# Deformable convolution, gated-FFN attention and a recurrent cell over image tokens

A Trainium2 kernel in raw Bass, and a series of changes to it. Each change is traced through the code, then its result is given.

The kernel runs one instruction stream per engine and orders them only with semaphores. A first phase normalises the input, computes nine deformable-convolution taps for each of four images as matmuls, layer-normalises the result and builds keys and values. A second phase walks global steps `g` in `EVERY`: each step in `0 <= g < LAST` advances a recurrent cell by one token, and attention and feed-forward work for chunk `m` of 32 tokens is placed beside it at offsets `o` from -2, where `o` = 0 lies 38 steps before the chunk's first cell step. The eight PSUM banks are renamed between phases, and in the second phase `b_ig` and `b_o` hold gate sums while `fill` writes dummy matmuls into `b_fill`. Finished chunks go through the two slots of `OUT` and are stored by the sync engine, which counts them on `stored`.

## The inputs

The reference program's inputs, by name, type and shape:

~~~text
x: float32 [4, 16, 16, 64]
L0_conv_offset_w: float32 [3, 3, 64, 27]
L0_conv_offset_b: float32 [1, 1, 1, 27]
L0_conv_dcn_weight: float32 [64, 64, 3, 3]
L1_attn_w_qkv: float32 [768, 64]
L1_attn_w_out: float32 [64, 256]
L1_attn_b_out: float32 [64]
L1_attn_w1: float32 [256, 64]
L1_attn_wv: float32 [256, 64]
L1_attn_w2: float32 [64, 256]
L1_attn_ln1_g: float32 [64]
L1_attn_ln1_b: float32 [64]
L1_attn_ln2_g: float32 [64]
L1_attn_ln2_b: float32 [64]
L1_ffn_U_i: float32 [64, 64]
L1_ffn_V_i: float32 [64, 64]
L1_ffn_b_i: float32 [64]
L1_ffn_U_f: float32 [64, 64]
L1_ffn_V_f: float32 [64, 64]
L1_ffn_b_f: float32 [64]
L1_ffn_U_c: float32 [64, 64]
L1_ffn_V_c: float32 [64, 64]
L1_ffn_b_c: float32 [64]
L1_ffn_U_o: float32 [64, 64]
L1_ffn_V_o: float32 [64, 64]
L1_ffn_b_o: float32 [64]
~~~

## The kernel

This version passes the check below.

~~~python
from contextlib import ExitStack
import numpy as np
import concourse.bass as bass
from concourse import mybir
F32 = mybir.dt.float32
BF16 = mybir.dt.bfloat16
ALU = mybir.AluOpType
ACT = mybir.ActivationFunctionType
AX = mybir.AxisListType
P = 128
B, SIDE, C = 4, 16, 64
N = SIDE * SIDE
TAPS = 9
OFFS = 3 * TAPS
HALVES = N // P
HEADS, HD = 8, 32
HG = HEADS * HD // P
HPG = HEADS // HG
DFF = 256
FT = DFF // P
TT = 32
NT = N // TT
STEPS = TT
CHUNK = 16
LEAD = 38
OUT_LAG = 2
GN_EPS = LN_EPS = 1e-5
STEP_COLS = 1800
K_ID, K_PAIR, K_MASK, K_BASE, K_GRID = 0, 128, 256, 260, 296
K_END = 312
CW_OW, CW_DW = 0, TAPS * 2 * OFFS
CW_OB = CW_DW + TAPS * C
CW_END = CW_OB + 1
AW_QKV, AW_OUT, AW_W1, AW_WV = 0, 768, 768 + HG * C, 768 + HG * C + DFF
AW_W2 = AW_WV + DFF
AW_BO = AW_W2 + FT * C
AW_END = AW_BO + 1
LW_V, LW_U, LW_END = 0, 3 * C, 6 * C
VEC_BO, VEC_G1, VEC_B1, VEC_G2, VEC_B2 = range(5)
def hybrid_kernel(nc, x_fm2, x_fm, conv_w, attn_w, lstm_w, vecs, consts, out):
    ctx = ExitStack()
    with ctx:
        def sb(name, shape, dt=F32):
            return ctx.enter_context(nc.sbuf_tensor(name, shape, dt))
        def bank(name):
            return ctx.enter_context(nc.psum_tensor(name, [P, 512], F32))
        def sem(name):
            return ctx.enter_context(nc.semaphore(name))
        X2 = sb("X2", [P, 2, N])
        X = sb("X", [C, B, N])
        CW = sb("CW", [P, CW_END])
        AW = sb("AW", [P, AW_END])
        LW = sb("LW", [C + 1, LW_END])
        VEC = sb("VEC", [P, 5, C])
        K = sb("K", [P, K_END])
        ident = K[:, K_ID:K_ID + P]
        pair = K[:, K_PAIR:K_PAIR + P]
        head_mask = K[:, K_MASK:K_MASK + HPG]
        base = K[:, K_BASE:K_BASE + 36].rearrange("p (h k d) -> p h k d", h=2, d=2)
        grid = K[:, K_GRID:K_GRID + SIDE]
        OW = CW[:, CW_OW:CW_DW].rearrange("p (t o) -> p t o", t=TAPS)
        DW = CW[:, CW_DW:CW_OB]
        OB = CW[0:2 * OFFS, CW_OB:CW_OB + 1]
        gstat = sb("gstat", [P, 2, 6])
        gmv = sb("gmv", [P, 2, 2])
        gsq = sb("gsq", [P, 2, 1])
        gme = sb("gme", [P, 2, 2])
        gvar = sb("gvar", [P, 2, 1])
        grs = sb("grs", [P, 2, 1])
        XN = sb("XN", [P, 2, SIDE + 2, SIDE + 2])
        XC = sb("XC", [P, 2, N])
        OM = sb("OM", [2 * OFFS, 2, N])
        POS = sb("POS", [P, 2, B, TAPS, HALVES])
        MK = sb("MK", [P, B, TAPS, HALVES])
        HAT = sb("HAT", [P, 2, B, TAPS, HALVES, SIDE])
        A = sb("A", [P, 4, HALVES, N])
        AT = sb("AT", [P, 4, 2, HALVES, P])
        Z = sb("Z", [P, 2, B, TAPS, C])
        T0F = sb("T0F", [C, NT, B, TT])
        T0 = sb("T0", [P, NT, C])
        st0 = sb("st0", [P, NT, 6])
        mv0 = sb("mv0", [P, NT, 2])
        rs0 = sb("rs0", [P, NT, 1])
        Y = sb("Y", [P, NT, C])
        YB = sb("YB", [P, NT, C])
        TB = sb("TB", [P, NT, C])
        YF = sb("YF", [C, B, N])
        KF = sb("KF", [P, HG, B, N])
        V = sb("V", [P, B, HALVES, HEADS * HD])
        QB = sb("QB", [P, HG, B, HPG, TT])
        nmax = sb("nmax", [P, 2])
        rsum = sb("rsum", [P, 2])
        rinv = sb("rinv", [P, 2])
        E = sb("E", [P, 2, N])
        ET = sb("ET", [P, 2, HALVES, P])
        O = sb("O", [P, HG, B, TT])
        AY = sb("AY", [C, P])
        R1 = sb("R1", [P, C])
        R2 = sb("R2", [P, C])
        X1 = sb("X1", [P, C])
        GE = sb("GE", [P, FT, P])
        FF = sb("FF", [P, FT, P])
        st = sb("st", [P, 3, 6])
        mv = sb("mv", [P, 3, 2])
        rs = sb("rs", [P, 3, 1])
        half_neg = sb("half_neg", [P, NT])
        T1 = sb("T1", [P, NT, C])
        LN3 = sb("LN3", [P, C])
        XT = sb("XT", [C + 1, NT, B, TT])
        VW = sb("VW", [P, 3, C])
        UW = sb("UW", [C + 1, 3, C])
        H = sb("H", [P, STEPS, B])
        HF = sb("HF", [C, B, TT])
        SA = sb("SA", [C, 2, B, 4])
        CS = sb("CS", [C, B, 4])
        TO = sb("TO", [C, B])
        OUT = sb("OUT", [P, 2, C])
        FB = sb("FB", [P, 512], BF16)
        banks = [bank(f"bank{i}") for i in range(8)]
        b_misc, b_om, b_omt = banks[0], banks[1], banks[2]
        b_z = banks[3:7]
        b_at = banks[1:4]
        b_cv = banks[4:6]
        b_ig, b_o, b_fill, b_s0, b_s1, b_et, b_pv, b_t = banks
        b_s = [b_s0, b_s1]
        b_w = [b_pv, b_t]
        TC = b_o[0:C, 256:256 + B]
        ld_x, ld_x1, ld_cw, ld_aw, ld_lw, ld_k, ld_v, zeroed = (sem(n) for n in (
            "ld_x", "ld_x1", "ld_cw", "ld_aw", "ld_lw", "ld_k", "ld_v", "zeroed"))
        v_link = sem("v_link")
        p_link = sem("p_link")
        gn_sent, gn_avg, gn_var, gn_rs, xn_done, xc_done = (sem(n) for n in (
            "gn_sent", "gn_avg", "gn_var", "gn_rs", "xn_done", "xc_done"))
        om_mm, om_sb, omt_done, mask_act, mask_done, dist, hat_abs, hat_act, hat_done = (sem(n) for n in (
            "om_mm", "om_sb", "omt_done", "mask_act", "mask_done", "dist", "hat_abs", "hat_act", "hat_done"))
        z_mm, z_sb, a_done, at_mm, at_sb, cv_mm, t0f_done = (sem(n) for n in (
            "z_mm", "z_sb", "a_done", "at_mm", "at_sb", "cv_mm", "t0f_done"))
        t0_mm, t0_sb, ln0_mv, ln0_rs, y_done, yt_mm, yf_done, kv_mm, kv_sb, yb_done = (sem(n) for n in (
            "t0_mm", "t0_sb", "ln0_mv", "ln0_rs", "y_done", "yt_mm", "yf_done", "kv_mm", "kv_sb", "yb_done"))
        q_mm, q_done, s_mm, s_max, e_done, e_inv, e_norm, et_mm, et_sb, pv_mm, o_done = (sem(n) for n in (
            "q_mm", "q_done", "s_mm", "s_max", "e_done", "e_inv", "e_norm", "et_mm", "et_sb", "pv_mm", "o_done"))
        y_mm, r_done, ay_done, h_mm, ge_done, ff_done, ff_mm, t_mv, t_rs, t1_done, ln3_done, xt_mm, xt_done = (
            sem(n) for n in ("y_mm", "r_done", "ay_done", "h_mm", "ge_done", "ff_done", "ff_mm", "t_mv",
                             "t_rs", "t1_done", "ln3_done", "xt_mm", "xt_done"))
        t_link = sem("t_link")
        st_done = sem("st_done")
        tp_link = sem("tp_link")
        lw_done, ig_mm, o_mm, gates, o_gate, u_done, cell, tanh_c, h_done = (sem(n) for n in (
            "lw_done", "ig_mm", "o_mm", "gates", "o_gate", "u_done", "cell", "tanh_c", "h_done"))
        hf_done, out_mm, out_add, stored = (sem(n) for n in ("hf_done", "out_mm", "out_add", "stored"))
        block = ctx.enter_context(nc.Block())
        GROUPS = [(b, k) for b in range(B) for k in range(TAPS)]
        UNITS = [(hg, b) for hg in range(HG) for b in range(B)]
        NU = len(UNITS)
        LAST = NT * STEPS
        def start(m):
            return m * STEPS - LEAD
        def at(g):
            return [(m, g - start(m)) for m in range(NT) if -2 <= g - start(m) < LEAD]
        def leaving(g):
            m, o = divmod(g - OUT_LAG, STEPS)
            return m - 1 if o == 0 and 1 <= m <= NT else None
        EVERY = range(start(0) - 2, LAST + 8)
        @block.sync
        def _(sp):
            sp.dma_start(X2[:], x_fm2).then_inc(ld_x, 16)
            sp.dma_start(CW[:], conv_w).then_inc(ld_cw, 16)
            sp.dma_start(AW[:], attn_w).then_inc(ld_aw, 16)
            sp.dma_start(VEC[:], vecs.rearrange("(o v) c -> o v c", o=1).to_broadcast([P, 5, C])).then_inc(ld_v, 16)
            for m in range(NT):
                sp.wait_ge(out_add, m + 1)
                if m >= 1:
                    sp.wait_ge(stored, 16 * B * m)
                for b in range(B):
                    sp.dma_start(out[b, m * TT:(m + 1) * TT, :], OUT[TT * b:TT * (b + 1), m % 2, :]).then_inc(stored, 16)
            sp.wait_ge(stored, NT * 16 * B)
        @block.gpsimd
        def _(pool):
            def link(ins, n=[0]):
                n[0] += 1
                ins.then_inc(p_link, 1)
                pool.wait_ge(p_link, n[0])
            nc.gpsimd.memset(XN[:], 0.0).then_inc(zeroed, 1)
            nc.gpsimd.memset(half_neg[:], -0.5).then_inc(zeroed, 1)
            nc.gpsimd.memset(H[:], 0.0).then_inc(zeroed, 1)
            nc.gpsimd.memset(VW[:], 0.0).then_inc(zeroed, 1)
            nc.gpsimd.memset(XT[:], 1.0).then_inc(zeroed, 1)
            nc.gpsimd.memset(SA[:], 1.0).then_inc(zeroed, 1)
            nc.gpsimd.memset(CS[:], 0.0).then_inc(zeroed, 1)
            nc.gpsimd.memset(FB[:], 0.0).then_inc(zeroed, 1)
            nc.gpsimd.memset(QB[:], 0.0).then_inc(zeroed, 1)
            pool.wait_ge(zeroed, 9)
            nc.gpsimd.memset(SA[:, :, :, 0], 0.0).then_inc(zeroed, 1)
            pool.wait_ge(gn_var, 1)
            link(nc.gpsimd.tensor_scalar(gvar[:], gvar[:], GN_EPS, None, ALU.add))
            nc.gpsimd.tensor_tensor(grs[:, :, 0], gvar[:, :, 0], half_neg[:, 0:2], ALU.pow).then_inc(gn_rs, 1)
            pool.wait_ge(ld_lw, 16)
            for g, s in ((0, 0.5), (1, 1.0), (2, 0.5)):
                nc.gpsimd.tensor_scalar(VW[0:C, g, :], LW[0:C, LW_V + C * g:LW_V + C * (g + 1)], 0.5 * s, None,
                                        ALU.mult).then_inc(lw_done, 1)
                nc.gpsimd.tensor_scalar(UW[:, g, :], LW[:, LW_U + C * g:LW_U + C * (g + 1)], s, None,
                                        ALU.mult).then_inc(lw_done, 1)
            pool.wait_ge(ln0_mv, NT)
            link(nc.gpsimd.tensor_scalar(rs0[:, :, 0], mv0[:, :, 1], LN_EPS, None, ALU.add))
            nc.gpsimd.tensor_tensor(rs0[:, :, 0], rs0[:, :, 0], half_neg[:], ALU.pow).then_inc(ln0_rs, 1)
            pool.wait_ge(ld_v, 16)
            pool.wait_ge(t0_sb, 1)
            nc.gpsimd.tensor_tensor(TB[:], T0[:], VEC[:, VEC_B2:VEC_B2 + 1, :].to_broadcast([P, NT, C]),
                                    ALU.add).then_inc(yb_done, 1)
            pool.wait_ge(y_done, NT)
            nc.gpsimd.tensor_tensor(YB[:], Y[:], VEC[:, VEC_BO:VEC_BO + 1, :].to_broadcast([P, NT, C]),
                                    ALU.add).then_inc(yb_done, 1)
            for g in EVERY:
                for m, o in at(g):
                    if o in (24, 29, 32):
                        j = (24, 29, 32).index(o)
                        i = 3 * m + j + 1
                        pool.wait_ge(t_mv, i)
                        nc.gpsimd.tensor_scalar(rs[:, j, :], mv[:, j, 1:2], LN_EPS, None, ALU.add).then_inc(tp_link, 1)
                        pool.wait_ge(tp_link, i)
                        nc.gpsimd.tensor_tensor(rs[:, j, :], rs[:, j, :], half_neg[:, 0:1], ALU.pow).then_inc(t_rs, 1)
                if g > 0 and g % STEPS == 0 and g <= LAST:
                    m = g // STEPS - 1
                    if m >= 1:
                        pool.wait_ge(out_mm, m)
                    pool.wait_ge(h_done, g)
                    nc.gpsimd.tensor_copy(HF[:, :, 0:STEPS - 1], H[0:C, 1:STEPS, :].rearrange("p s b -> p b s")
                                          ).then_inc(hf_done, 1)
                    nc.gpsimd.tensor_copy(HF[:, :, STEPS - 1], H[0:C, 0, :]).then_inc(hf_done, 1)
        @block.tensor
        def _(pe):
            pe.wait_ge(ld_k, 16)
            pe.wait_ge(gn_sent, 2)
            nc.tensor.matmul(b_misc[:, 0:4], pair, gme[:].rearrange("p j s -> p (j s)"),
                             start=True, stop=True).then_inc(gn_avg, 1)
            pe.wait_ge(ld_cw, 16)
            pe.wait_ge(xn_done, 2)
            for t in range(TAPS):
                dy, dx = t // 3, t % 3
                mm = nc.tensor.matmul(b_om[0:2 * OFFS, :].rearrange("p (j y x) -> p j y x", j=2, y=SIDE), OW[:, t, :],
                                      XN[:, :, dy:dy + SIDE, dx:dx + SIDE], start=(t == 0), stop=(t == TAPS - 1))
            mm.then_inc(om_mm, 1)
            def z(i):
                b, pt = divmod(i, 2)
                r = slice(C * (b % 2), C * (b % 2) + C)
                if i >= 2:
                    pe.wait_ge(z_sb, 2 * (i - 1))
                for m in range(2):
                    nc.tensor.matmul(b_z[2 * (i % 2) + m][:, 0:288],
                                     XC[r, b // 2, P * pt:P * (pt + 1)], DW[r, 288 * m:288 * (m + 1)],
                                     start=True, stop=True).then_inc(z_mm, 1)
            pe.wait_ge(xc_done, 2)
            z(0)
            z(1)
            pe.wait_ge(om_sb, 1)
            for i in range(4):
                j, h = divmod(i, 2)
                mm = nc.tensor.transpose(b_omt[:, 54 * i:54 * (i + 1)], OM[:, j, P * h:P * (h + 1)],
                                         ident[0:54, 0:54])
            mm.then_inc(omt_done, 1)
            for i in range(2, 2 * B):
                z(i)
            def turn(g):
                pe.wait_ge(a_done, g + 1)
                if g == 0:
                    pe.wait_ge(dist, B)
                    pe.wait_ge(z_sb, 4 * B)
                if g >= 3:
                    pe.wait_ge(at_sb, g - 2)
                for pt in range(2):
                    for h in range(HALVES):
                        q = 2 * pt + h
                        mm = nc.tensor.transpose(b_at[g % 3][:, P * q:P * (q + 1)],
                                                 A[:, g % 4, h, P * pt:P * (pt + 1)], ident)
                mm.then_inc(at_mm, 1)
            def gather(g):
                b, k = GROUPS[g]
                pe.wait_ge(at_sb, g + 1)
                if k == 0 and b >= 2:
                    pe.wait_ge(t0f_done, 2 * (b - 1))
                for pt in range(2):
                    mm = nc.tensor.matmul(b_cv[b % 2][C * pt:C * (pt + 1), 0:N], Z[:, pt, b, k, :],
                                          AT[:, g % 4, pt, :, :], start=(k == 0), stop=(k == TAPS - 1))
                mm.then_inc(cv_mm, 1)
            for g in range(len(GROUPS) + 1):
                if g < len(GROUPS):
                    turn(g)
                if g >= 1:
                    gather(g - 1)
            pe.wait_ge(t0f_done, 2 * B)
            for n in range(NT):
                mm = nc.tensor.transpose(b_misc[:, C * n:C * (n + 1)], T0F[:, n, :, :].rearrange("p b t -> p (b t)"), ident[0:C, 0:C])
            mm.then_inc(t0_mm, 1)
            for i in range(2):
                for n in range(4 * i, 4 * i + 4):
                    pe.wait_ge(y_done, n + 1)
                    mm = nc.tensor.transpose(banks[1 + i][0:C, P * (n % 4):P * (n % 4 + 1)], Y[:, n, :], ident)
                mm.then_inc(yt_mm, 1)
            pe.wait_ge(ld_aw, 16)
            pe.wait_ge(yf_done, 2)
            for i in range(4):
                hg, m = divmod(i, 2)
                nc.tensor.matmul(banks[3 + i][:], AW[0:C, AW_QKV + 256 + P * hg:AW_QKV + 256 + P * (hg + 1)],
                                 YF[:, 2 * m:2 * m + 2, :], start=True, stop=True).then_inc(kv_mm, 1)
            for i in range(4):
                if i == 3:
                    pe.wait_ge(kv_sb, 1)
                bk = [banks[7], banks[1], banks[2], banks[3]][i]
                for h in range(HALVES):
                    mm = nc.tensor.matmul(bk[:, 256 * h:256 * (h + 1)], YF[:, i, P * h:P * (h + 1)],
                                          AW[0:C, AW_QKV + 512:AW_QKV + 768], start=True, stop=True)
                mm.then_inc(kv_mm, 1)
            pe.wait_ge(kv_sb, 8)
            def queries(m):
                if m >= 1:
                    pe.wait_ge(et_sb, NU * m)
                for hg in range(HG):
                    mm = nc.tensor.matmul(b_et[:, P * hg:P * (hg + 1)], AW[0:C, AW_QKV + P * hg:AW_QKV + P * (hg + 1)],
                                          YF[:, :, TT * m:TT * (m + 1)], start=True, stop=True)
                mm.then_inc(q_mm, 1)
                return 4 * HG * P
            def scores(m, u):
                hg, b = UNITS[u]
                i = NU * m + u
                if b == 0:
                    pe.wait_ge(q_done, NU * m + HPG * (hg + 1))
                if i >= 2:
                    pe.wait_ge(e_done, i - 1)
                nc.tensor.matmul(b_s[i % 2][:, 0:N], QB[:, hg, b, :, :].rearrange("p h t -> p (h t)"), KF[:, hg, b, :],
                                 start=True, stop=True).then_inc(s_mm, 1)
                return 4 * N
            def turn_probs(m, u):
                i = NU * m + u
                if u == 0:
                    pe.wait_ge(q_done, NU * (m + 1))
                elif i >= 1:
                    pe.wait_ge(et_sb, i)
                pe.wait_ge(e_norm, i + 1)
                for h in range(HALVES):
                    mm = nc.tensor.transpose(b_et[:, P * h:P * (h + 1)], E[:, i % 2, P * h:P * (h + 1)], ident)
                mm.then_inc(et_mm, 1)
                return 4 * P
            def weigh(m, u):
                hg, b = UNITS[u]
                i = NU * m + u
                pe.wait_ge(et_sb, i + 1)
                if u == 0 and m >= 1:
                    pe.wait_ge(o_done, NU * (m - 1) + HPG)
                if u == B and m >= 1:
                    pe.wait_ge(xt_done, m)
                if u == B and m >= 2:
                    pe.wait_ge(out_add, m - 1)
                for h in range(HALVES):
                    mm = nc.tensor.matmul(b_w[hg][:, P * b:P * (b + 1)], V[:, b, h, P * hg:P * (hg + 1)],
                                          ET[:, i % 2, h, :], start=(h == 0), stop=(h == HALVES - 1),
                                          skip_group_check=True)
                mm.then_inc(pv_mm, 1)
                return 4 * HALVES * P
            def project(m):
                pe.wait_ge(o_done, NU * (m + 1))
                for hg in range(HG):
                    nc.tensor.matmul(b_t[:, 0:C], O[:, hg, :, :].rearrange("p b t -> p (b t)"),
                                     AW[:, AW_OUT + C * hg:AW_OUT + C * (hg + 1)], start=(hg == 0), stop=(hg == HG - 1))
                for hg in range(HG):
                    mm = nc.tensor.matmul(b_t[0:C, P:2 * P], AW[:, AW_OUT + C * hg:AW_OUT + C * (hg + 1)],
                                          O[:, hg, :, :], start=(hg == 0), stop=(hg == HG - 1))
                mm.then_inc(y_mm, 1)
                return 4 * HG * 2 * P
            def widen(m):
                pe.wait_ge(ay_done, m + 1)
                pe.wait_ge(r_done, 2 * m + 1)
                for j in range(2 * FT):
                    mm = nc.tensor.matmul(b_t[:, P * j:P * (j + 1)], AW[0:C, AW_W1 + P * j:AW_W1 + P * (j + 1)],
                                          AY[:], start=True, stop=True)
                mm.then_inc(h_mm, 1)
                return 4 * 2 * FT * P
            def narrow(m):
                pe.wait_ge(ff_done, m + 1)
                for j in range(FT):
                    mm = nc.tensor.matmul(b_t[:, 0:C], FF[:, j, :], AW[:, AW_W2 + C * j:AW_W2 + C * (j + 1)],
                                          start=(j == 0), stop=(j == FT - 1))
                mm.then_inc(ff_mm, 1)
                return 4 * FT * P
            def turn_input(m):
                pe.wait_ge(ln3_done, m + 1)
                nc.tensor.transpose(b_t[0:C, 0:P], LN3[:], ident).then_inc(xt_mm, 1)
                return 2 * P
            def turn_states(m):
                pe.wait_ge(hf_done, 2 * (m + 1))
                pe.wait_ge(xt_done, min(m + 2, NT))
                nc.tensor.transpose(b_t[:, 0:C], HF[:].rearrange("p b s -> p (b s)"), ident[0:C, 0:C]).then_inc(out_mm, 1)
                return 2 * P
            def beside(g):
                cols = 0
                for m, o in at(g):
                    if o == -2:
                        cols += queries(m)
                    if o in range(0, 2 * NU, 2):
                        cols += scores(m, o // 2)
                    if o in range(3, 3 + 2 * NU, 2):
                        cols += turn_probs(m, (o - 3) // 2)
                    if o in range(5, 5 + 2 * NU, 2):
                        cols += weigh(m, (o - 5) // 2)
                    if o == 22:
                        cols += project(m)
                    if o == 24:
                        cols += widen(m)
                    if o == 27:
                        cols += narrow(m)
                    if o == 34:
                        cols += turn_input(m)
                if leaving(g) is not None:
                    cols += turn_states(leaving(g))
                return cols
            def preload(s, gate, dst, width, off, first):
                m, c = divmod(s // CHUNK, STEPS // CHUNK)
                o = dst[0:C, 0:CHUNK * width].rearrange("p (s q) -> p s q", q=width)[:, :, off:off + B]
                r = XT[:, m, :, CHUNK * c:CHUNK * (c + 1)].rearrange("p b s -> p s b")
                nc.tensor.matmul(o, UW[:, gate, :], r, start=first, stop=True, skip_group_check=True)
            def preload_ig(s):
                if s >= 1:
                    pe.wait_ge(gates, s)
                pe.wait_ge(xt_done, s // STEPS + 1)
                preload(s, 0, b_ig, 2 * B, 0, True)
                preload(s, 1, b_ig, 2 * B, B, False)
            def fill(cols):
                while cols >= 128:
                    n = min(cols, 512)
                    nc.tensor.matmul(b_fill[:, 0:n], FB[:, 0:P], FB[:, 0:n], start=True, stop=True)
                    cols -= n
            for g in EVERY:
                if g == 0:
                    pe.wait_ge(lw_done, 6)
                    pe.wait_ge(zeroed, 10)
                    preload_ig(0)
                if 0 <= g < LAST:
                    sc = g % CHUNK
                    if g >= 1:
                        pe.wait_ge(h_done, g)
                    for gate in range(2):
                        mm = nc.tensor.matmul(b_ig[0:C, 8 * sc + 4 * gate:8 * sc + 4 * gate + 4], VW[:, gate, :],
                                              H[:, g % STEPS, :], start=False, stop=True, skip_group_check=True)
                    mm.then_inc(ig_mm, 1)
                    if sc == 0:
                        preload(g, 2, b_o, B, 0, True)
                    nc.tensor.matmul(b_o[0:C, 4 * sc:4 * sc + 4], VW[:, 2, :], H[:, g % STEPS, :], start=False,
                                     stop=True, skip_group_check=True).then_inc(o_mm, 1)
                cols = beside(g)
                if 0 <= g < LAST:
                    if (g + 1) % CHUNK == 0 and g + 1 < LAST:
                        fill(STEP_COLS // 3 - cols)
                        preload_ig(g + 1)
                    else:
                        fill(STEP_COLS - cols)
        @block.scalar
        def _(act):
            act.dma_start(K[:], consts).then_inc(ld_k, 16)
            act.dma_start(X[:], x_fm).then_inc(ld_x1, 16)
            act.dma_start(LW[:], lstm_w).then_inc(ld_lw, 16)
            act.wait_ge(gn_rs, 1)
            act.wait_ge(xn_done, 2)
            for j in range(2):
                nc.scalar.copy(XC[:, j, :].rearrange("p (y x) -> p y x", y=SIDE), XN[:, j, 1:SIDE + 1, 1:SIDE + 1]
                               ).then_inc(xc_done, 1)
            def z_out(i):
                b, pt = divmod(i, 2)
                for m in range(2):
                    act.wait_ge(z_mm, 2 * i + m + 1)
                    nc.scalar.copy(Z[:, pt, b, :, :].rearrange("p k f -> p (k f)")[:, 288 * m:288 * (m + 1)],
                                   b_z[2 * (i % 2) + m][:, 0:288]).then_inc(z_sb, 1)
            act.wait_ge(om_mm, 1)
            nc.scalar.activation(OM[:].rearrange("p j q -> p (j q)"), b_om[0:2 * OFFS, :], ACT.Identity, bias=OB
                                 ).then_inc(om_sb, 1)
            z_out(0)
            z_out(1)
            act.wait_ge(omt_done, 1)
            for i in range(4):
                j, h = divmod(i, 2)
                src = b_omt[:, 54 * i:54 * (i + 1)].rearrange("p (b o) -> p b o", b=2)[:, :, 18:27]
                nc.scalar.activation(MK[:, 2 * j:2 * j + 2, :, h], src, ACT.Tanh, scale=0.5).then_inc(mask_act, 1)
            for b in range(B):
                v = HAT[:, :, b, :, :, :].rearrange("p d k h v -> p d (k h v)")
                act.wait_ge(dist, b + 1)
                nc.scalar.activation(v, v, ACT.Abs).then_inc(hat_abs, 1)
                act.wait_ge(hat_abs, b + 1)
                nc.scalar.activation(v, v, ACT.Relu, bias=1.0, scale=-1.0).then_inc(hat_act, 1)
                if b < 3:
                    z_out(2 * b + 2)
                    z_out(2 * b + 3)
            for g in range(len(GROUPS)):
                act.wait_ge(at_mm, g + 1)
                if g >= 4:
                    act.wait_ge(cv_mm, g - 3)
                nc.scalar.copy(AT[:, g % 4, :, :, :].rearrange("p a h q -> p (a h q)"), b_at[g % 3][:]
                               ).then_inc(at_sb, 1)
            act.wait_ge(t0_mm, 1)
            nc.scalar.copy(T0[:].rearrange("p n c -> p (n c)"), b_misc[:]).then_inc(t0_sb, 1)
            for i in range(2):
                act.wait_ge(yt_mm, i + 1)
                nc.scalar.copy(YF[:, :, P * i:P * (i + 1)].rearrange("p b (n t) -> p n b t", n=4),
                               banks[1 + i][0:C, :].rearrange("p (n b t) -> p n b t", n=4, b=B)).then_inc(yf_done, 1)
            for i in range(8):
                act.wait_ge(kv_mm, i + 1)
                if i < 4:
                    hg, m = divmod(i, 2)
                    nc.scalar.copy(KF[:, hg, 2 * m:2 * m + 2, :].rearrange("p b q -> p (b q)"), banks[3 + i][:]
                                   ).then_inc(kv_sb, 1)
                else:
                    bk = [banks[7], banks[1], banks[2], banks[3]][i - 4]
                    nc.scalar.copy(V[:, i - 4, :, :].rearrange("p h d -> p (h d)"), bk[:]).then_inc(kv_sb, 1)
            def blocks(m, hg):
                act.wait_ge(q_mm, m + 1)
                if m >= 1:
                    act.wait_ge(s_mm, NU * m)
                for h in range(HPG):
                    r = slice(HD * h, HD * (h + 1))
                    nc.scalar.mul(QB[r, hg, :, h, :], b_et[r, P * hg:P * (hg + 1)].rearrange("p (b t) -> p b t", b=B),
                                  HD ** -0.5).then_inc(q_done, 1)
            def exponents(m, u):
                i = NU * m + u
                act.wait_ge(s_max, i + 1)
                if i >= 2:
                    act.wait_ge(et_mm, i - 1)
                nc.scalar.activation(E[:, i % 2, :], b_s[i % 2][:, 0:N], ACT.Exp, bias=nmax[:, i % 2:i % 2 + 1],
                                     accum_out=rsum[:, i % 2:i % 2 + 1]).then_inc(e_done, 1)
            def turned(m, u):
                i = NU * m + u
                act.wait_ge(et_mm, i + 1)
                if i >= 2:
                    act.wait_ge(pv_mm, i - 1)
                nc.scalar.copy(ET[:, i % 2, :, :].rearrange("p h q -> p (h q)"), b_et[:, 0:N]).then_inc(et_sb, 1)
            def gelu(m):
                act.wait_ge(h_mm, m + 1)
                nc.scalar.activation(GE[:].rearrange("p j q -> p (j q)"), b_t[:, 0:FT * P], ACT.Gelu).then_inc(ge_done, 1)
            act.wait_ge(zeroed, 10)
            for g in EVERY:
                if 0 <= g < LAST:
                    sc = g % CHUNK
                    act.wait_ge(ig_mm, g + 1)
                    nc.scalar.activation(SA[:, :, :, 2], b_ig[0:C, 8 * sc:8 * sc + 8].rearrange("p (g b) -> p g b", g=2),
                                         ACT.Tanh).then_inc(gates, 1)
                    act.wait_ge(o_mm, g + 1)
                    nc.scalar.activation(TO[:], b_o[0:C, 4 * sc:4 * sc + 4], ACT.Tanh).then_inc(o_gate, 1)
                    act.wait_ge(cell, g + 1)
                    nc.scalar.activation(TC, CS[:, :, 3], ACT.Tanh, scale=0.5).then_inc(tanh_c, 1)
                for m, o in at(g):
                    if o in (-1, 0):
                        blocks(m, o + 1)
                    if o in range(1, 1 + 2 * NU, 2):
                        exponents(m, (o - 1) // 2)
                    if o in range(4, 4 + 2 * NU, 2):
                        turned(m, (o - 4) // 2)
                    if o == 25:
                        gelu(m)
        @block.vector
        def _(dve):
            def link(ins, n=[0]):
                n[0] += 1
                ins.then_inc(v_link, 1)
                dve.wait_ge(v_link, n[0])
            dve.wait_ge(ld_x, 16)
            for j in range(2):
                ins = nc.vector.bn_stats(gstat[:, j, :], X2[:, j, :])
            link(ins)
            for j in range(2):
                ins = nc.vector.bn_aggr(gmv[:, j, :], gstat[:, j, :])
            link(ins)
            nc.vector.tensor_copy(gme[:, :, 0:1], gmv[:, :, 0:1]).then_inc(gn_sent, 1)
            link(nc.vector.tensor_tensor(gsq[:], gmv[:, :, 0:1], gmv[:, :, 0:1], ALU.mult))
            nc.vector.tensor_tensor(gme[:, :, 1:2], gsq[:], gmv[:, :, 1:2], ALU.add).then_inc(gn_sent, 1)
            dve.wait_ge(gn_avg, 1)
            link(nc.vector.tensor_copy(gmv[:].rearrange("p j s -> p (j s)"), b_misc[:, 0:4]))
            link(nc.vector.tensor_tensor(gsq[:], gmv[:, :, 0:1], gmv[:, :, 0:1], ALU.mult))
            nc.vector.tensor_tensor(gvar[:], gmv[:, :, 1:2], gsq[:], ALU.subtract).then_inc(gn_var, 1)
            dve.wait_ge(zeroed, 1)
            dve.wait_ge(gn_rs, 1)
            for j in range(2):
                nc.vector.tensor_scalar(XN[:, j, 1:SIDE + 1, 1:SIDE + 1],
                                        X2[:, j, :].rearrange("p (y x) -> p y x", y=SIDE),
                                        gmv[:, j, 0:1], grs[:, j, :], ALU.subtract, ALU.mult).then_inc(xn_done, 1)
            dve.wait_ge(ld_k, 16)
            dve.wait_ge(omt_done, 1)
            dve.wait_ge(mask_act, 4)
            for i in range(4):
                j, h = divmod(i, 2)
                src = b_omt[:, 54 * i:54 * (i + 1)].rearrange("p (b o) -> p b o", b=2)[:, :, 0:18].rearrange(
                    "p b (k d) -> p b k d", d=2)
                for bb in range(2):
                    ins = nc.vector.tensor_tensor(POS[:, :, 2 * j + bb, :, h].rearrange("p d k -> p k d"),
                                                  src[:, bb], base[:, h], ALU.add)
            link(ins)
            pos = POS[:].rearrange("p d b k h -> p (d b k h)")
            nc.vector.tensor_scalar(MK[:], MK[:], 0.5, 0.5, ALU.mult, ALU.add)
            link(nc.vector.tensor_scalar(pos, pos, 0.0, float(SIDE + 1), ALU.max, ALU.min))
            for b in range(B):
                kh = TAPS * HALVES
                p_b = POS[:, :, b, :, :].rearrange("p d k h -> p d (k h)")
                nc.vector.tensor_tensor(HAT[:, :, b, :, :, :].rearrange("p d k h v -> p d (k h) v"),
                                        p_b[:, :, :, None].to_broadcast([P, 2, kh, SIDE]),
                                        grid[:, None, None, :].to_broadcast([P, 2, kh, SIDE]),
                                        ALU.subtract).then_inc(dist, 1)
            def masked(b):
                dve.wait_ge(hat_act, b + 1)
                v = HAT[:, 0, b, :, :, :].rearrange("p k h v -> p (k h) v")
                m = MK[:, b, :, :].rearrange("p k h -> p (k h)")
                link(nc.vector.tensor_tensor(v, v, m[:, :, None].to_broadcast([P, TAPS * HALVES, SIDE]), ALU.mult))
            def sampled(b):
                dve.wait_ge(cv_mm, TAPS * (b + 1))
                if b == 0:
                    dve.wait_ge(ld_x1, 16)
                low, high = (b_cv[b % 2][C * i:C * (i + 1), 0:N].rearrange("p (n t) -> p n t", t=TT) for i in range(2))
                nc.vector.tensor_tensor(T0F[:, :, b, :], low, X[:, b, :].rearrange("p (n t) -> p n t", t=TT), ALU.add
                                        ).then_inc(t0f_done, 1)
                dve.wait_ge(t0f_done, 2 * b + 1)
                nc.vector.tensor_tensor(T0F[:, :, b, :], high, T0F[:, :, b, :], ALU.add).then_inc(t0f_done, 1)
            for g, (b, k) in enumerate(GROUPS):
                if k == 0:
                    masked(b)
                if g >= 4:
                    dve.wait_ge(at_mm, g - 3)
                sh = [P, HALVES, SIDE, SIDE]
                nc.vector.tensor_tensor(A[:, g % 4, :, :].rearrange("p h (y x) -> p h y x", y=SIDE),
                                        HAT[:, 0, b, k, :, :, None].to_broadcast(sh),
                                        HAT[:, 1, b, k, :, None, :].to_broadcast(sh), ALU.mult).then_inc(a_done, 1)
                if k == 7 and b >= 1:
                    sampled(b - 1)
            sampled(B - 1)
            dve.wait_ge(t0_sb, 1)
            for n in range(NT):
                ins = nc.vector.bn_stats(st0[:, n, :], T0[:, n, :])
            link(ins)
            for n in range(NT):
                nc.vector.bn_aggr(mv0[:, n, :], st0[:, n, :]).then_inc(ln0_mv, 1)
            dve.wait_ge(ln0_rs, 1)
            for n in range(NT):
                nc.vector.tensor_scalar(Y[:, n, :], T0[:, n, :], mv0[:, n, 0:1], rs0[:, n, :], ALU.subtract,
                                        ALU.mult).then_inc(y_done, 1)
            dve.wait_ge(yb_done, 2)
            def largest(m, u):
                i = NU * m + u
                dve.wait_ge(s_mm, i + 1)
                nc.vector.tensor_reduce(nmax[:, i % 2:i % 2 + 1], b_s[i % 2][:, 0:N], AX.X, ALU.max, negate=True
                                        ).then_inc(s_max, 1)
            def inverse_sum(m, u):
                i = NU * m + u
                dve.wait_ge(e_done, i + 1)
                nc.vector.reciprocal(rinv[:, i % 2:i % 2 + 1], rsum[:, i % 2:i % 2 + 1]).then_inc(e_inv, 1)
            def normalised(m, u):
                i = NU * m + u
                dve.wait_ge(e_inv, i + 1)
                nc.vector.tensor_scalar(E[:, i % 2, :], E[:, i % 2, :], rinv[:, i % 2:i % 2 + 1], None, ALU.mult
                                        ).then_inc(e_norm, 1)
            def head_out(m, hg, h):
                dve.wait_ge(pv_mm, NU * m + B * (hg + 1))
                r = slice(HD * h, HD * (h + 1))
                nc.vector.tensor_copy(O[r, hg, :, :], b_w[hg][r, :].rearrange("p (b h t) -> p b h t", b=B, h=HPG)[:, :, h, :]
                                      ).then_inc(o_done, 1)
            def norm_stats(m, j, src):
                nc.vector.bn_stats(st[:, j, :], src).then_inc(st_done, 1)
            def norm_aggr(m, j):
                dve.wait_ge(st_done, 3 * m + j + 1)
                nc.vector.bn_aggr(mv[:, j, :], st[:, j, :]).then_inc(t_mv, 1)
            def norm_apply(m, j, dst, src):
                dve.wait_ge(t_rs, 3 * m + j + 1)
                return nc.vector.tensor_scalar(dst, src, mv[:, j, 0:1], rs[:, j, :], ALU.subtract, ALU.mult)
            def first(g):
                for m, o in at(g):
                    if o in range(1, 1 + 2 * NU, 2):
                        largest(m, (o - 1) // 2)
                    if o in range(2, 2 + 2 * NU, 2):
                        inverse_sum(m, (o - 2) // 2)
                    if o == 23:
                        dve.wait_ge(y_mm, m + 1)
                        nc.vector.tensor_scalar(AY[:], b_t[0:C, P:2 * P], AW[0:C, AW_BO:AW_BO + 1], None, ALU.add
                                                ).then_inc(ay_done, 1)
                    if o == 25:
                        norm_apply(m, 0, X1[:], R1[:]).then_inc(t_link, 1)
                    if o == 26:
                        dve.wait_ge(ge_done, m + 1)
                        nc.vector.tensor_tensor(FF[:].rearrange("p j q -> p (j q)"), b_t[:, FT * P:2 * FT * P],
                                                GE[:].rearrange("p j q -> p (j q)"), ALU.mult).then_inc(ff_done, 1)
                    if o == 28:
                        dve.wait_ge(ff_mm, m + 1)
                        dve.wait_ge(t_link, 5 * m + 3)
                        nc.vector.tensor_tensor(R2[:], b_t[:, 0:C], X1[:], ALU.add).then_inc(r_done, 1)
                    if o == 30:
                        norm_apply(m, 1, R2[:], R2[:]).then_inc(t_link, 1)
                    if o == 31:
                        dve.wait_ge(t_link, 5 * m + 5)
                        nc.vector.tensor_tensor(T1[:, m, :], R2[:], TB[:, m, :], ALU.add).then_inc(t1_done, 1)
                    if o == 33:
                        norm_apply(m, 2, LN3[:], T1[:, m, :]).then_inc(ln3_done, 1)
                    if o == 36:
                        dve.wait_ge(xt_mm, m + 1)
                        nc.vector.tensor_copy(XT[0:C, m, :, :].rearrange("p b t -> p (b t)"), b_t[0:C, 0:P]
                                              ).then_inc(xt_done, 1)
                if leaving(g - 1) is not None:
                    m = leaving(g - 1)
                    dve.wait_ge(out_mm, m + 1)
                    if m >= 2:
                        dve.wait_ge(stored, 16 * B * (m - 1))
                    nc.vector.scalar_tensor_tensor(out=OUT[:, m % 2, :], in0=b_t[:, 0:C], scalar=0.5, in1=T1[:, m, :],
                                                   op0=ALU.mult, op1=ALU.add).then_inc(out_add, 1)
            def second(g):
                for m, o in at(g):
                    if o in range(2, 2 + 2 * NU, 2):
                        normalised(m, (o - 2) // 2)
                    if o == 20:
                        head_out(m, 1, 0)
                        head_out(m, 1, 1)
                    if o == 21:
                        head_out(m, 1, 3)
                    if o == 23:
                        nc.vector.tensor_tensor(R1[:], b_t[:, 0:C], YB[:, m, :], ALU.add).then_inc(r_done, 1)
                    if o == 24:
                        norm_aggr(m, 0)
                    if o == 29:
                        norm_aggr(m, 1)
                    if o == 32:
                        norm_aggr(m, 2)
            def third(g):
                for m, o in at(g):
                    if o in range(12, 12 + HPG):
                        head_out(m, 0, o - 12)
                    if o == 20:
                        head_out(m, 1, 2)
                    if o == 23:
                        dve.wait_ge(r_done, 2 * m + 1)
                        norm_stats(m, 0, R1[:])
                    if o == 25:
                        dve.wait_ge(t_link, 5 * m + 1)
                        nc.vector.tensor_tensor(X1[:], X1[:], VEC[:, VEC_G1, :], ALU.mult).then_inc(t_link, 1)
                    if o == 26:
                        dve.wait_ge(t_link, 5 * m + 2)
                        nc.vector.tensor_tensor(X1[:], X1[:], VEC[:, VEC_B1, :], ALU.add).then_inc(t_link, 1)
                    if o == 28:
                        dve.wait_ge(r_done, 2 * m + 2)
                        norm_stats(m, 1, R2[:])
                    if o == 30:
                        dve.wait_ge(t_link, 5 * m + 4)
                        nc.vector.tensor_tensor(R2[:], R2[:], VEC[:, VEC_G2, :], ALU.mult).then_inc(t_link, 1)
                    if o == 31:
                        dve.wait_ge(t1_done, m + 1)
                        norm_stats(m, 2, T1[:, m, :])
            for g in EVERY:
                cell_step = 0 <= g < LAST
                first(g)
                if cell_step:
                    if g >= 1:
                        dve.wait_ge(h_done, g)
                    nc.vector.scalar_tensor_tensor(out=SA[:, 0, :, 3], in0=H[0:C, g % STEPS, :], scalar=0.5,
                                                   in1=CS[:, :, 3], op0=ALU.mult, op1=ALU.mult).then_inc(u_done, 1)
                second(g)
                if cell_step:
                    dve.wait_ge(gates, g + 1)
                    dve.wait_ge(u_done, g + 1)
                    nc.vector.tensor_tensor_scan(CS[:].rearrange("p b q -> p (b q)"),
                                                 SA[:, 0, :, :].rearrange("p b q -> p (b q)"),
                                                 SA[:, 1, :, :].rearrange("p b q -> p (b q)"), 0.0,
                                                 op0=ALU.add, op1=ALU.mult).then_inc(cell, 1)
                third(g)
                if cell_step:
                    dve.wait_ge(tanh_c, g + 1)
                    dve.wait_ge(o_gate, g + 1)
                    if g % STEPS == 0 and g >= STEPS:
                        dve.wait_ge(hf_done, 2 * (g // STEPS))
                    nc.vector.scalar_tensor_tensor(out=H[0:C, (g + 1) % STEPS, :], in0=TO[:], scalar=1.0, in1=TC,
                                                   op0=ALU.add, op1=ALU.mult).then_inc(h_done, 1)
def shape_constants():
    k = np.zeros((P, K_END), np.float32)
    p = np.arange(P)
    k[p, K_ID + p] = 1.0
    k[:, K_PAIR:K_PAIR + P] = np.where(p[:, None] // 2 == p[None, :] // 2, 0.5, 0.0)
    k[:, K_MASK:K_MASK + HPG] = np.where(p[:, None] // HD == np.arange(HPG)[None, :], HD ** -0.5, 0.0)
    base = np.zeros((P, HALVES, TAPS, 2), np.float32)
    for h in range(HALVES):
        for t in range(TAPS):
            base[:, h, t, 0] = (P * h + p) // SIDE + 1 + t // 3 - 1
            base[:, h, t, 1] = p % SIDE + 1 + t % 3 - 1
    k[:, K_BASE:K_BASE + 36] = base.reshape(P, 36)
    k[:, K_GRID:K_GRID + SIDE] = np.arange(1, SIDE + 1)
    return k
def packed(i):
    f = {n: np.asarray(a) for n, a in i.items()}
    x = f["x"].reshape(B // 2, 2, N, C)
    a = {}
    a["x_fm2"] = np.ascontiguousarray(x.transpose(1, 3, 0, 2).reshape(P, 2, N))
    a["x_fm"] = np.ascontiguousarray(f["x"].reshape(B, N, C).transpose(2, 0, 1))
    cw = np.zeros((P, CW_END), np.float32)
    ow = f["L0_conv_offset_w"].reshape(TAPS, C, OFFS).transpose(1, 0, 2)
    dw = f["L0_conv_dcn_weight"].transpose(1, 2, 3, 0).reshape(C, TAPS * C)
    for h in range(2):
        r = slice(C * h, C * (h + 1))
        cw[r, 0:CW_DW].reshape(C, TAPS, 2, OFFS)[:, :, h, :] = ow
        cw[r, CW_DW:CW_OB] = dw
        cw[OFFS * h:OFFS * (h + 1), CW_OB] = f["L0_conv_offset_b"].reshape(OFFS)
    a["conv_w"] = cw
    aw = np.zeros((P, AW_END), np.float32)
    aw[0:C, AW_QKV:AW_OUT] = f["L1_attn_w_qkv"].T
    aw[:, AW_OUT:AW_W1] = f["L1_attn_w_out"].T.reshape(HG, P, C).transpose(1, 0, 2).reshape(P, HG * C)
    aw[0:C, AW_W1:AW_WV] = f["L1_attn_w1"].T
    aw[0:C, AW_WV:AW_W2] = f["L1_attn_wv"].T
    aw[:, AW_W2:AW_BO] = f["L1_attn_w2"].T.reshape(FT, P, C).transpose(1, 0, 2).reshape(P, FT * C)
    aw[0:C, AW_BO] = f["L1_attn_b_out"]
    a["attn_w"] = aw
    lw = np.zeros((C + 1, LW_END), np.float32)
    for j, g in enumerate("ico"):
        lw[0:C, LW_V + C * j:LW_V + C * (j + 1)] = f[f"L1_ffn_V_{g}"]
        lw[0:C, LW_U + C * j:LW_U + C * (j + 1)] = f[f"L1_ffn_U_{g}"]
        lw[C, LW_U + C * j:LW_U + C * (j + 1)] = f[f"L1_ffn_b_{g}"]
    a["lstm_w"] = lw
    a["vecs"] = np.stack([f[f"L1_attn_{n}"] for n in ("b_out", "ln1_g", "ln1_b", "ln2_g", "ln2_b")])
    a["consts"] = shape_constants()
    return a
def kernel(**inputs):
    import concourse.bacc as _bacc
    from concourse.bass_utils import run_bass_kernel_spmd as _run
    nc = _bacc.Bacc("TRN2", target_bir_lowering=False, num_devices=1)
    arrays = packed(inputs)
    args = [nc.dram_tensor(f"in_{n}", a.shape, F32, kind="ExternalInput").ap() for n, a in arrays.items()]
    out = nc.dram_tensor("out_0_dram", (B, N, C), F32, kind="ExternalOutput").ap()
    hybrid_kernel(nc, *args, out)
    r = _run(nc, [{f"in_{n}": a for n, a in arrays.items()}], core_ids=[0])
    return r.results[0]["out_0_dram"].reshape(B, SIDE, SIDE, C)
~~~

## The check

Each version is built for the chip and then run in the instruction-level simulator with its race detector on. The run must end, and the outputs must be finite and agree with the reference within bounds. A version can fail by a data race (a PSUM bank conflict among them), a semaphore race, a deadlock, NaN or inf, wrong values, a read of memory that it has not written, or a refusal by the build. The simulator fills memory that was never written with NaN and refuses most reads of bytes that still belong to an earlier tile.

## Change 1, to the kernel above

~~~diff
--- before.py
+++ after.py
@@ -169,8 +169,6 @@
             sp.dma_start(VEC[:], vecs.rearrange("(o v) c -> o v c", o=1).to_broadcast([P, 5, C])).then_inc(ld_v, 16)
             for m in range(NT):
                 sp.wait_ge(out_add, m + 1)
-                if m >= 1:
-                    sp.wait_ge(stored, 16 * B * m)
                 for b in range(B):
                     sp.dma_start(out[b, m * TT:(m + 1) * TT, :], OUT[TT * b:TT * (b + 1), m % 2, :]).then_inc(stored, 16)
             sp.wait_ge(stored, NT * 16 * B)
~~~

The change removes the sync engine's wait on `stored` before each chunk's output DMAs, so chunk m's stores are issued as soon as `out_add` reaches m + 1. Two things are to be checked: whether `stored` reaching `16 * B * (m - 1)` proves that chunk m - 2's stores have finished reading `OUT[:, m % 2, :]`, and whether the last wait on `stored` still covers every store.

`OUT` has two slots, chosen by `m % 2`. Each chunk is stored by B = 4 DMAs of 16 increments, 64 in all. Before the vector engine writes slot 0 for m = 2 it waits for `stored` to reach `16 * B * (m - 1)` = 64, meaning chunk 0's four stores. Before a chunk's stores the sync engine now waits only for `out_add`, so at `out_add` = 2 it issues chunk 1's four stores while chunk 0's can still be in flight.

The Trainium skill's page "DMA: Bandwidth & Descriptors" states that a DMA's increments come from engines that finish independently, and that completion is not FIFO per issuing engine. Three stores of chunk 0 and one of chunk 1 also make 48 + 16 = 64. The wait then passes while the fourth store of chunk 0 still reads `OUT[:, 0, :]`, which the vector engine overwrites.

The last wait asks for `NT * 16 * B` = 512. There are 32 stores of 16, so 512 needs every one, and that place holds. The wait for 64 is ambiguous between two chunks: a semaphore race.

Verdict: it fails with a semaphore race.

Result: the version failed with a semaphore race.

~~~text
SemaphoreRace: DVE (I-6791) waits for semaphore $181 stored >= 64, which can be met by SP (I-57) (incremented it to 16), SP (I-58) (incremented it to 32), SP (I-59) (incremented it to 48), SP (I-60) (incremented it to 64) and also by SP (I-62) (incremented it to 80), SP (I-63) (incremented it to 96), SP (I-64) (incremented it to 112), SP (I-65) (incremented it to 128): on hardware the wait may pass after either.
~~~

## Change 2, to the kernel above

~~~diff
--- before.py
+++ after.py
@@ -21,6 +21,7 @@
 TT = 32
 NT = N // TT
 STEPS = TT
+HC = C // 2
 CHUNK = 16
 LEAD = 38
 OUT_LAG = 2
@@ -112,7 +113,6 @@
         H = sb("H", [P, STEPS, B])
         HF = sb("HF", [C, B, TT])
         SA = sb("SA", [C, 2, B, 4])
-        CS = sb("CS", [C, B, 4])
         TO = sb("TO", [C, B])
         OUT = sb("OUT", [P, 2, C])
         FB = sb("FB", [P, 512], BF16)
@@ -124,7 +124,8 @@
         b_ig, b_o, b_fill, b_s0, b_s1, b_et, b_pv, b_t = banks
         b_s = [b_s0, b_s1]
         b_w = [b_pv, b_t]
-        TC = b_o[0:C, 256:256 + B]
+        CS = b_fill[0:C, 0:4 * B].rearrange("p (b q) -> p b q", q=4)
+        TC = b_fill[0:C, 4 * B:5 * B]
         ld_x, ld_x1, ld_cw, ld_aw, ld_lw, ld_k, ld_v, zeroed = (sem(n) for n in (
             "ld_x", "ld_x1", "ld_cw", "ld_aw", "ld_lw", "ld_k", "ld_v", "zeroed"))
         v_link = sem("v_link")
@@ -147,6 +148,7 @@
         tp_link = sem("tp_link")
         lw_done, ig_mm, o_mm, gates, o_gate, u_done, cell, tanh_c, h_done = (sem(n) for n in (
             "lw_done", "ig_mm", "o_mm", "gates", "o_gate", "u_done", "cell", "tanh_c", "h_done"))
+        cs_zero = sem("cs_zero")
         hf_done, out_mm, out_add, stored = (sem(n) for n in ("hf_done", "out_mm", "out_add", "stored"))
         block = ctx.enter_context(nc.Block())
         GROUPS = [(b, k) for b in range(B) for k in range(TAPS)]
@@ -186,10 +188,9 @@
             nc.gpsimd.memset(VW[:], 0.0).then_inc(zeroed, 1)
             nc.gpsimd.memset(XT[:], 1.0).then_inc(zeroed, 1)
             nc.gpsimd.memset(SA[:], 1.0).then_inc(zeroed, 1)
-            nc.gpsimd.memset(CS[:], 0.0).then_inc(zeroed, 1)
             nc.gpsimd.memset(FB[:], 0.0).then_inc(zeroed, 1)
             nc.gpsimd.memset(QB[:], 0.0).then_inc(zeroed, 1)
-            pool.wait_ge(zeroed, 9)
+            pool.wait_ge(zeroed, 8)
             nc.gpsimd.memset(SA[:, :, :, 0], 0.0).then_inc(zeroed, 1)
             pool.wait_ge(gn_var, 1)
             link(nc.gpsimd.tensor_scalar(gvar[:], gvar[:], GN_EPS, None, ALU.add))
@@ -431,21 +432,22 @@
             for g in EVERY:
                 if g == 0:
                     pe.wait_ge(lw_done, 6)
-                    pe.wait_ge(zeroed, 10)
+                    pe.wait_ge(zeroed, 9)
                     preload_ig(0)
                 if 0 <= g < LAST:
                     sc = g % CHUNK
                     if g >= 1:
                         pe.wait_ge(h_done, g)
                     for gate in range(2):
-                        mm = nc.tensor.matmul(b_ig[0:C, 8 * sc + 4 * gate:8 * sc + 4 * gate + 4], VW[:, gate, :],
-                                              H[:, g % STEPS, :], start=False, stop=True, skip_group_check=True)
+                        for r in (slice(0, HC), slice(HC, C)):
+                            mm = nc.tensor.matmul(b_ig[r, 8 * sc + 4 * gate:8 * sc + 4 * gate + 4], VW[:, gate, r],
+                                                  H[:, g % STEPS, :], start=False, stop=True, skip_group_check=True)
                     mm.then_inc(ig_mm, 1)
                     if sc == 0:
                         preload(g, 2, b_o, B, 0, True)
                     nc.tensor.matmul(b_o[0:C, 4 * sc:4 * sc + 4], VW[:, 2, :], H[:, g % STEPS, :], start=False,
                                      stop=True, skip_group_check=True).then_inc(o_mm, 1)
-                cols = beside(g)
+                cols = beside(g) - 1500 * any(o in (2, 26) for m, o in at(g))
                 if 0 <= g < LAST:
                     if (g + 1) % CHUNK == 0 and g + 1 < LAST:
                         fill(STEP_COLS // 3 - cols)
@@ -532,7 +534,7 @@
             def gelu(m):
                 act.wait_ge(h_mm, m + 1)
                 nc.scalar.activation(GE[:].rearrange("p j q -> p (j q)"), b_t[:, 0:FT * P], ACT.Gelu).then_inc(ge_done, 1)
-            act.wait_ge(zeroed, 10)
+            act.wait_ge(zeroed, 9)
             for g in EVERY:
                 if 0 <= g < LAST:
                     sc = g % CHUNK
~~~

The change moves `CS` and `TC` into `b_fill`, drops the memset of `CS`, lowers the `zeroed` thresholds, splits the `b_ig` gate matmuls by partition halves and lowers `cols` on some steps. Two things are to be checked: whether every element of `CS` is written before the first step reads it, and whether the matmuls of `fill` leave the bytes of `CS` and `TC` alone while these are live.

No line zeroes `CS` before step 0, and `cs_zero` is neither raised nor awaited. Bank 2 is not unwritten, though: for i = 2 the value matmuls fill `banks[2]`, 512 columns on 128 partitions. At g = 0 these leftovers are multiplied by `H[0:C, 0, :]`, which is zero, so this place does no harm. Eight memsets and the one on `SA` give the `zeroed` count of 9.

At g = 0 chunk 1 stands at o = 6, `beside` returns 4 * 256 = 1024 and `fill(776)` begins with n = 512. It writes `b_fill[:, 0:512]`, over `CS` (columns 0 to 15) and `TC` (16 to 19) on partitions 0 to 63. The vector engine reads `CS[:, :, 3]` in its `u_done` instruction of the same step. The newest vector result the tensor engine has awaited is `e_norm` 10, from g = -2; `h_done` is first awaited at g = 1.

Nothing orders the write and the read. The Trainium skill's page "PSUM — Partial Sum Buffer" makes this a bank collision. Even without collisions, `fill` would later overwrite live cell state with zeros.

Verdict: it fails with a data race.

Result: the version failed with a data race.

~~~text
PsumBankConflict: PSUM bank conflict (core 0): PE WRITE(bank2) and the earlier DVE READ(bank2) both use PSUM bank 2, partitions 0-31, and nothing orders them: the earlier instruction is DVE instruction #157 and engine PE is only synchronized with DVE instructions through #154. Two engines may not access one 2048-byte PSUM bank within the same 32-partition quadrant at the same time, reads included and whether or not their bytes overlap (here partitions 0-63 on DVE and 0-127 on PE): the bank is one single-ported RAM per partition and the hardware does not arbitrate. On trn2 the NEFF runs to completion and NRT reports TRAINIUM_NC_ERROR_TYPE_PSUM_COLLISION (NRT_EXEC_COMPLETED_WITH_ERR, code 1004), a colliding read can return corrupted data and a colliding Activation or DVE write is mostly dropped; measured for every pairing of a PE write, an Activation read or write and a DVE read or write in one block, clean across quadrants and across banks. Order the two with a semaphore wait, or put them on different banks. (neuron-cc's scheduler fences such pairs, in a pass concourse does not run; Tile serializes the accesses to each PSUM bank.)
[cut]
~~~

## Change 3, to the kernel above

~~~diff
--- before.py
+++ after.py
@@ -21,6 +21,7 @@
 TT = 32
 NT = N // TT
 STEPS = TT
+HC = C // 2
 CHUNK = 16
 LEAD = 38
 OUT_LAG = 2
@@ -297,10 +298,11 @@
                     mm = nc.tensor.transpose(banks[1 + i][0:C, P * (n % 4):P * (n % 4 + 1)], Y[:, n, :], ident)
                 mm.then_inc(yt_mm, 1)
             pe.wait_ge(ld_aw, 16)
+            pe.wait_ge(zeroed, 10)
             pe.wait_ge(yf_done, 2)
             for i in range(4):
                 hg, m = divmod(i, 2)
-                nc.tensor.matmul(banks[3 + i][:], AW[0:C, AW_QKV + 256 + P * hg:AW_QKV + 256 + P * (hg + 1)],
+                nc.tensor.matmul(banks[3 + i][:], AW[:, AW_QKV + 256 + P * hg:AW_QKV + 256 + P * (hg + 1)],
                                  YF[:, 2 * m:2 * m + 2, :], start=True, stop=True).then_inc(kv_mm, 1)
             for i in range(4):
                 if i == 3:
@@ -308,14 +310,14 @@
                 bk = [banks[7], banks[1], banks[2], banks[3]][i]
                 for h in range(HALVES):
                     mm = nc.tensor.matmul(bk[:, 256 * h:256 * (h + 1)], YF[:, i, P * h:P * (h + 1)],
-                                          AW[0:C, AW_QKV + 512:AW_QKV + 768], start=True, stop=True)
+                                          AW[:, AW_QKV + 512:AW_QKV + 768], start=True, stop=True)
                 mm.then_inc(kv_mm, 1)
             pe.wait_ge(kv_sb, 8)
             def queries(m):
                 if m >= 1:
                     pe.wait_ge(et_sb, NU * m)
                 for hg in range(HG):
-                    mm = nc.tensor.matmul(b_et[:, P * hg:P * (hg + 1)], AW[0:C, AW_QKV + P * hg:AW_QKV + P * (hg + 1)],
+                    mm = nc.tensor.matmul(b_et[:, P * hg:P * (hg + 1)], AW[:, AW_QKV + P * hg:AW_QKV + P * (hg + 1)],
                                           YF[:, :, TT * m:TT * (m + 1)], start=True, stop=True)
                 mm.then_inc(q_mm, 1)
                 return 4 * HG * P
@@ -370,7 +372,7 @@
                 pe.wait_ge(ay_done, m + 1)
                 pe.wait_ge(r_done, 2 * m + 1)
                 for j in range(2 * FT):
-                    mm = nc.tensor.matmul(b_t[:, P * j:P * (j + 1)], AW[0:C, AW_W1 + P * j:AW_W1 + P * (j + 1)],
+                    mm = nc.tensor.matmul(b_t[:, P * j:P * (j + 1)], AW[:, AW_W1 + P * j:AW_W1 + P * (j + 1)],
                                           AY[:], start=True, stop=True)
                 mm.then_inc(h_mm, 1)
                 return 4 * 2 * FT * P
@@ -438,14 +440,15 @@
                     if g >= 1:
                         pe.wait_ge(h_done, g)
                     for gate in range(2):
-                        mm = nc.tensor.matmul(b_ig[0:C, 8 * sc + 4 * gate:8 * sc + 4 * gate + 4], VW[:, gate, :],
-                                              H[:, g % STEPS, :], start=False, stop=True, skip_group_check=True)
+                        for r in (slice(0, HC), slice(HC, C)):
+                            mm = nc.tensor.matmul(b_ig[r, 8 * sc + 4 * gate:8 * sc + 4 * gate + 4], VW[:, gate, r],
+                                                  H[:, g % STEPS, :], start=False, stop=True, skip_group_check=True)
                     mm.then_inc(ig_mm, 1)
                     if sc == 0:
                         preload(g, 2, b_o, B, 0, True)
                     nc.tensor.matmul(b_o[0:C, 4 * sc:4 * sc + 4], VW[:, 2, :], H[:, g % STEPS, :], start=False,
                                      stop=True, skip_group_check=True).then_inc(o_mm, 1)
-                cols = beside(g)
+                cols = beside(g) - 1500 * any(o in (2, 26) for m, o in at(g))
                 if 0 <= g < LAST:
                     if (g + 1) % CHUNK == 0 and g + 1 < LAST:
                         fill(STEP_COLS // 3 - cols)
~~~

The change passes all rows of `AW` to the key, value, query and `widen` matmuls, adds a wait on `zeroed`, splits the `b_ig` gate matmuls in halves and lowers `cols` on some steps. Two things are to be checked: whether both operands of each `AW` matmul span the same contraction partitions, and whether the half matmuls add onto the preloaded `b_ig` columns on all `C` partitions before `ig_mm` rises.

`AW` is `[P, AW_END]`, so `AW[:, AW_QKV + 256 + P * hg:AW_QKV + 256 + P * (hg + 1)]` enters the first key matmul as lhsT with 128 partitions. Its rhs is `YF[:, 2 * m:2 * m + 2, :]`, and `YF = sb("YF", [C, B, N])` has 64. A matmul computes lhsT.T @ rhs and contracts over the partitions, so the two counts have to agree. `packed` leaves rows 64 to 127 of these `AW` columns zero, but `YF` has no rows to pair with them.

The mismatch of 128 against 64 is met at i = 0 of the key loop, while the kernel is being built. The value matmuls, `queries` and `widen` carry the same fault against `YF` or `AY`, but stand later.

The half matmuls are sound: `VW[:, gate, r]` and `H` both have 128 partitions, r covers 0:32 and 32:64 of the preloaded columns, and `ig_mm` rides on the last of the four. The wait for `zeroed` 10 matches ten memsets. The build stops before any of this runs.

Verdict: the build refuses it.

Result: the version was refused by the build.

~~~text
AssertionError: matmul contraction dimension (K) mismatch: lhsT has 128, rhs has 64
  line 825, in kernel: hybrid_kernel(nc, *args, out)
  line 231, in hybrid_kernel: @block.tensor
  line 305, in _: nc.tensor.matmul(banks[3 + i][:], AW[:, AW_QKV + 256 + P * hg:AW_QKV + 256 + P * (hg + 1)],
~~~

## Change 4, to the kernel above

~~~diff
--- before.py
+++ after.py
@@ -21,6 +21,7 @@
 TT = 32
 NT = N // TT
 STEPS = TT
+HC = C // 2
 CHUNK = 16
 LEAD = 38
 OUT_LAG = 2
@@ -147,6 +148,7 @@
         tp_link = sem("tp_link")
         lw_done, ig_mm, o_mm, gates, o_gate, u_done, cell, tanh_c, h_done = (sem(n) for n in (
             "lw_done", "ig_mm", "o_mm", "gates", "o_gate", "u_done", "cell", "tanh_c", "h_done"))
+        cs_zero = sem("cs_zero")
         hf_done, out_mm, out_add, stored = (sem(n) for n in ("hf_done", "out_mm", "out_add", "stored"))
         block = ctx.enter_context(nc.Block())
         GROUPS = [(b, k) for b in range(B) for k in range(TAPS)]
@@ -438,14 +440,15 @@
                     if g >= 1:
                         pe.wait_ge(h_done, g)
                     for gate in range(2):
-                        mm = nc.tensor.matmul(b_ig[0:C, 8 * sc + 4 * gate:8 * sc + 4 * gate + 4], VW[:, gate, :],
-                                              H[:, g % STEPS, :], start=False, stop=True, skip_group_check=True)
+                        for r in (slice(0, HC), slice(HC, C)):
+                            mm = nc.tensor.matmul(b_ig[r, 8 * sc + 4 * gate:8 * sc + 4 * gate + 4], VW[:, gate, r],
+                                                  H[:, g % STEPS, :], start=False, stop=True, skip_group_check=True)
                     mm.then_inc(ig_mm, 1)
                     if sc == 0:
                         preload(g, 2, b_o, B, 0, True)
                     nc.tensor.matmul(b_o[0:C, 4 * sc:4 * sc + 4], VW[:, 2, :], H[:, g % STEPS, :], start=False,
                                      stop=True, skip_group_check=True).then_inc(o_mm, 1)
-                cols = beside(g)
+                cols = beside(g) - 1500 * any(o in (2, 26) for m, o in at(g))
                 if 0 <= g < LAST:
                     if (g + 1) % CHUNK == 0 and g + 1 < LAST:
                         fill(STEP_COLS // 3 - cols)
~~~

The change splits each gate matmul into `b_ig` into two of `HC` output partitions, subtracts 1500 from `cols` on some steps and adds an unused semaphore `cs_zero`. Two things are to be checked: whether both halves accumulate onto the preloaded values of `b_ig` and are complete when `ig_mm` rises, and whether `fill`, given a larger count, still issues legal matmuls into columns of `b_fill` that nothing reads.

`preload` writes `b_ig[0:C, ...]`, 64 partitions, for both gates over 16 steps. Its first matmul has `start=True` and clears the written bits of quadrants 0 and 1. The second finds its own columns clear and overwrites them, so all 128 columns end with their bits set in both quadrants. The halves take r = 0:32 and 32:64, one quadrant each, with 32 columns of `VW` and the full 128-row contraction, and `start=False` adds onto the preload. Matmuls complete in program order, and `mm` is the last of the four, so `ig_mm` reaches g + 1 with all of `0:C` summed before the scalar engine reads it.

At o = 2, `beside` gives 1280, so `fill` gets 1800 - 1280 + 1500 = 2020: three matmuls of 512 and one of 484. At o = 26 it gives 0, and 3300 becomes six of 512 and one of 228. None exceeds the 512 fp32 columns of a bank.

`b_fill` is `banks[2]`. Its last earlier reader, a value copy, is covered by `pe.wait_ge(kv_sb, 8)`, and no line of the step loop reads it. `cs_zero` has no user.

Verdict: it passes the check.

Result: the version passed the check.

## Change 5, on top of change 4

~~~diff
--- before.py
+++ after.py
@@ -125,7 +125,8 @@
         b_ig, b_o, b_fill, b_s0, b_s1, b_et, b_pv, b_t = banks
         b_s = [b_s0, b_s1]
         b_w = [b_pv, b_t]
-        TC = b_o[0:C, 256:256 + B]
+        CS = b_fill[0:C, 0:4 * B].rearrange("p (b q) -> p b q", q=4)
+        TC = b_fill[0:C, 4 * B:5 * B]
         ld_x, ld_x1, ld_cw, ld_aw, ld_lw, ld_k, ld_v, zeroed = (sem(n) for n in (
             "ld_x", "ld_x1", "ld_cw", "ld_aw", "ld_lw", "ld_k", "ld_v", "zeroed"))
         v_link = sem("v_link")
@@ -188,10 +189,9 @@
             nc.gpsimd.memset(VW[:], 0.0).then_inc(zeroed, 1)
             nc.gpsimd.memset(XT[:], 1.0).then_inc(zeroed, 1)
             nc.gpsimd.memset(SA[:], 1.0).then_inc(zeroed, 1)
-            nc.gpsimd.memset(CS[:], 0.0).then_inc(zeroed, 1)
             nc.gpsimd.memset(FB[:], 0.0).then_inc(zeroed, 1)
             nc.gpsimd.memset(QB[:], 0.0).then_inc(zeroed, 1)
-            pool.wait_ge(zeroed, 9)
+            pool.wait_ge(zeroed, 8)
             nc.gpsimd.memset(SA[:, :, :, 0], 0.0).then_inc(zeroed, 1)
             pool.wait_ge(gn_var, 1)
             link(nc.gpsimd.tensor_scalar(gvar[:], gvar[:], GN_EPS, None, ALU.add))
@@ -428,12 +428,12 @@
             def fill(cols):
                 while cols >= 128:
                     n = min(cols, 512)
-                    nc.tensor.matmul(b_fill[:, 0:n], FB[:, 0:P], FB[:, 0:n], start=True, stop=True)
+                    nc.tensor.matmul(b_fill[C:P, 0:n], FB[:, 0:C], FB[:, 0:n], start=True, stop=True)
                     cols -= n
             for g in EVERY:
                 if g == 0:
                     pe.wait_ge(lw_done, 6)
-                    pe.wait_ge(zeroed, 10)
+                    pe.wait_ge(zeroed, 9)
                     preload_ig(0)
                 if 0 <= g < LAST:
                     sc = g % CHUNK
@@ -535,7 +535,7 @@
             def gelu(m):
                 act.wait_ge(h_mm, m + 1)
                 nc.scalar.activation(GE[:].rearrange("p j q -> p (j q)"), b_t[:, 0:FT * P], ACT.Gelu).then_inc(ge_done, 1)
-            act.wait_ge(zeroed, 10)
+            act.wait_ge(zeroed, 9)
             for g in EVERY:
                 if 0 <= g < LAST:
                     sc = g % CHUNK
@@ -639,6 +639,8 @@
                 nc.vector.tensor_scalar(Y[:, n, :], T0[:, n, :], mv0[:, n, 0:1], rs0[:, n, :], ALU.subtract,
                                         ALU.mult).then_inc(y_done, 1)
             dve.wait_ge(yb_done, 2)
+            dve.wait_ge(kv_sb, 8)
+            nc.vector.memset(CS, 0.0).then_inc(cs_zero, 1)
             def largest(m, u):
                 i = NU * m + u
                 dve.wait_ge(s_mm, i + 1)
@@ -751,13 +753,15 @@
                 if cell_step:
                     if g >= 1:
                         dve.wait_ge(h_done, g)
+                    else:
+                        dve.wait_ge(cs_zero, 1)
                     nc.vector.scalar_tensor_tensor(out=SA[:, 0, :, 3], in0=H[0:C, g % STEPS, :], scalar=0.5,
                                                    in1=CS[:, :, 3], op0=ALU.mult, op1=ALU.mult).then_inc(u_done, 1)
                 second(g)
                 if cell_step:
                     dve.wait_ge(gates, g + 1)
                     dve.wait_ge(u_done, g + 1)
-                    nc.vector.tensor_tensor_scan(CS[:].rearrange("p b q -> p (b q)"),
+                    nc.vector.tensor_tensor_scan(CS.rearrange("p b q -> p (b q)"),
                                                  SA[:, 0, :, :].rearrange("p b q -> p (b q)"),
                                                  SA[:, 1, :, :].rearrange("p b q -> p (b q)"), 0.0,
                                                  op0=ALU.add, op1=ALU.mult).then_inc(cell, 1)
~~~

The change places `CS` and `TC` in `b_fill`, confines `fill` to partitions `C:P`, zeroes `CS` on the vector engine and lowers the `zeroed` thresholds. Two things are to be checked: whether `fill` shares no partition quadrant of the bank with `CS` and `TC`, and whether the memset of `CS` comes after the last earlier use of `banks[2]` and before the first read of `CS`.

`fill` now writes `b_fill[C:P, 0:n]` from the 64 columns `FB[:, 0:C]`: partitions 64 to 127, quadrants 2 and 3. `CS` and `TC` lie on `0:C`, quadrants 0 and 1. The Trainium skill's page "PSUM — Partial Sum Buffer" allows simultaneous access to different quadrants of a bank and limits the clearing of written bits to the quadrants written, so the two regions are independent. In quadrants 0 and 1 the scalar tanh waits for `cell` g + 1. The vector engine touches the bank again only after `tanh_c` g + 1, and each of its instructions takes at most one PSUM input.

The last earlier use of `banks[2]` is the scalar copy at i = 6, after its value matmuls. `kv_sb` receives exactly eight increments, so `dve.wait_ge(kv_sb, 8)` places the memset after that copy. The step loop's matmuls then avoid `b_fill[0:C]`. The memset raises `cs_zero`, and at g = 0 the vector engine waits for it before reading `CS[:, :, 3]`.

Eight memsets precede `pool.wait_ge(zeroed, 8)`, and the one on `SA[:, :, :, 0]` makes nine, which the lowered waits of the tensor and scalar engines require.

Verdict: it passes the check.

Result: the version passed the check.
